# A change to a kernel

A Trainium2 kernel in Tile for eight cores. Each change is traced through the code before it is run; then its result is given, and at the end why.

## The inputs

From the reference program:

~~~python
kernel_name = 'mk_adaln_d1_jaxref_r4_0fc955'
~~~

The reference program's inputs, by name, type and shape, before any split over the cores:

~~~text
L0_attn_x: bfloat16 [2, 2048, 256]
L0_attn_ln_w: bfloat16 [256]
L0_attn_ln_b: bfloat16 [256]
L0_attn_f_W_in: bfloat16 [1024, 256]
L0_attn_f_W_conv: bfloat16 [512, 4]
L0_attn_f_b_conv: bfloat16 [512]
L0_attn_f_W_x: bfloat16 [48, 512]
L0_attn_f_W_dt: bfloat16 [512, 16]
L0_attn_f_b_dt: bfloat16 [512]
L0_attn_f_A_log: bfloat16 [512, 16]
L0_attn_f_D: bfloat16 [512]
L0_attn_f_W_out: bfloat16 [256, 512]
L0_attn_b_W_in: bfloat16 [1024, 256]
L0_attn_b_W_conv: bfloat16 [512, 4]
L0_attn_b_b_conv: bfloat16 [512]
L0_attn_b_W_x: bfloat16 [48, 512]
L0_attn_b_W_dt: bfloat16 [512, 16]
L0_attn_b_b_dt: bfloat16 [512]
L0_attn_b_A_log: bfloat16 [512, 16]
L0_attn_b_D: bfloat16 [512]
L0_attn_b_W_out: bfloat16 [256, 512]
L0_ffn_gate_w: bfloat16 [8, 256]
L0_ffn_w1: bfloat16 [8, 256, 256]
L0_ffn_b1: bfloat16 [8, 256]
L0_ffn_w2: bfloat16 [8, 256, 256]
L0_ffn_b2: bfloat16 [8, 256]
L0_ffn_w3: bfloat16 [8, 256, 256]
L0_ffn_b3: bfloat16 [8, 256]
L0_ffn_sw1: bfloat16 [512, 256]
L0_ffn_sw2: bfloat16 [512, 256]
L0_ffn_sw3: bfloat16 [256, 512]
L0_c: bfloat16 [2, 256]
L0_wmod: bfloat16 [256, 1536]
~~~

## The kernel

This version passes the check below. Parts that the changes do not touch are left out, as marked.

~~~python
import contextlib
import numpy as np
import concourse.bass as bass
import concourse.tile as tile
from concourse import mybir
F32 = mybir.dt.float32
BF16 = mybir.dt.bfloat16
AF = mybir.ActivationFunctionType
ALU = mybir.AluOpType
T, D, DI, NS, R = 2048, 256, 512, 8, 16
CH = 512
NCH = T // CH
# ... lines 13 to 15 left out
def _core_tables():
    eye = np.eye(128, dtype=np.float32)
# ... lines 18 to 28 left out
def kernel(tc, ins, outs):
# ... lines 30 to 33 left out
    G = lambda n: ins["L0_ffn_" + n]
# ... lines 35 to 41 left out
    eye_rev = np.concatenate([np.eye(128, dtype=np.float32), np.eye(128, dtype=np.float32)[::-1]], axis=1)
    cst = nc.inline_tensor(np.ascontiguousarray(eye_rev), name="eye_rev")
    ET = mybir.EngineType
    with contextlib.ExitStack() as es:
        cp = es.enter_context(tc.tile_pool(name="const", bufs=1))
        wk = es.enter_context(tc.tile_pool(name="work", bufs=2, reuse_waits="tile"))
        dp = es.enter_context(tc.tile_pool(name="dram", bufs=2, space=bass.MemoryType.DRAM))
        pm = es.enter_context(tc.tile_pool(name="pm", bufs=4, space=bass.MemoryType.PSUM))
        pb = es.enter_context(tc.tile_pool(name="pb", bufs=3, space=bass.MemoryType.PSUM))
        py = es.enter_context(tc.tile_pool(name="py", bufs=1, space=bass.MemoryType.PSUM))
        es.enter_context(tc.manual_schedule(engines={ET.PE, ET.Activation, ET.DVE, ET.Pool, ET.SP}))
        pro = tc.tile_pool(name="pro", bufs=1)
        pp = pro.__enter__()
        wide = [False]
        cnt = [0]
        def mm():
            if wide[0]:
                cnt[0] += 1
                if cnt[0] % 2:
                    return pb.tile([128, 512], F32, name="pd", tag="pd")
            return pm.tile([128, 512], F32, name="mm", tag="mm")
        xts = {}
        def load_x(c):
            xt = xts[c] = wk.tile([128, 4, 256], BF16, name="xt")
            for j in range(4):
                i = c * 4 + j
# ... lines 68 to 79 stand in the diff
        nc.scalar.dma_start(out=wmod[:, :, 0:512], in_=wm_in[:, :, 0:512])
        NV = 4 + 1 + 1 + 1 + NS
        vv, win, wxp, wdt, wou = {}, {}, {}, {}, {}
        r = lambda ap: ap.rearrange("(k p) f -> p k f", p=128)
        r1 = lambda ap: ap.rearrange("(k p o) -> p k o", p=128, o=1)
        for d in "fb":
            vv[d] = pp.tile([128, 4, NV], BF16, name="vec_" + d)
            win[d] = pp.tile([128, 8, 256], BF16, name="win_" + d)
            nc.scalar.dma_start(out=vv[d][:, :, 0:4], in_=r(P(d, "W_conv")[:, :]))
            nc.sync.dma_start(out=win[d][:, 0:4, :], in_=P(d, "W_in")[0:512, :].rearrange("(k p) f -> p k f", p=128))
        lnw = pp.tile([128, 2, 2], BF16, name="lnw")
        for i, n in enumerate(("ln_w", "ln_b")):
            nc.gpsimd.dma_start(out=lnw[:, :, i:i + 1], in_=ins["L0_attn_" + n][:].rearrange("(k p o) -> p k o", p=128, o=1))
        for d in "fb":
            t = vv[d]
            nc.gpsimd.dma_start(out=t[:, :, 4:5], in_=r1(P(d, "b_conv")[:]))
            wxp[d] = pp.tile([32, 512], BF16, name="wxp_" + d)
# ... lines 97 to 99 left out
        for d in "fb":
            t = vv[d]
            wdt[d] = pp.tile([128, 4, 16], BF16, name="wdt_" + d)
            nc.gpsimd.dma_start(out=wdt[d][:], in_=P(d, "W_dt")[:, :].rearrange("(k p) f -> p k f", p=128))
            nc.sync.dma_start(out=t[:, :, 5:6], in_=r1(P(d, "b_dt")[:]))
            nc.sync.dma_start(out=t[:, :, 6:7], in_=r1(P(d, "D")[:]))
            nc.sync.dma_start(out=t[:, :, 7:7 + NS], in_=r(P(d, "A_log")[:, bass.ds(nh * NS, NS)]))
            wou[d] = pp.tile([128, 2, 512], BF16, name="wou_" + d)
        nc.sync.dma_start(out=wmod[:, :, 512:1536], in_=wm_in[:, :, 512:1536])
        for d in "fb":
            nc.sync.dma_start(out=win[d][:, 4:8, :], in_=P(d, "W_in")[512:1024, :].rearrange("(k p) f -> p k f", p=128))
# ... lines 111 to 123 stand in the diff
            for _ in range(n):
                nc.tensor.matmul(warm[:], ones[:, 0:128], ones[:], start=True, stop=True)
        warm_pe(12)
        nc.gpsimd.memset(mhalf[:], -0.5)
        nc.gpsimd.affine_select(eye, ones[:, 0:128], pattern=[[1, 128]], compare_op=ALU.is_equal, fill=0.0, base=0, channel_multiplier=-1)
        nc.gpsimd.affine_select(rev, ones[:, 0:128], pattern=[[1, 128]], compare_op=ALU.is_equal, fill=0.0, base=-127, channel_multiplier=1)
        cS = cp.tile([128, 2, 3], BF16, name="cS")
        nc.scalar.activation(cS[:], cT[:], AF.Silu)
        ps = mm()
        for k in range(2):
            nc.tensor.matmul(ps[:], cS[:, k, 2:3].to_broadcast([128, 128]), wmod[:, k, 0:512], start=(k == 0), stop=(k == 1))
        sa_o = cp.tile([128, 256], F32, name="sa_o")
        ca_o = cp.tile([128, 256], F32, name="ca_o")
        nc.scalar.activation(ca_o[:], ps[:, 256:512], AF.Identity, bias=1.0)
        nc.scalar.copy(sa_o[:], ps[:, 0:256])
        def ln_stats(src, n, tagp):
            st = wk.tile([128, n, 6], F32, name="st", tag="st" + tagp)
            mv = wk.tile([128, n, 2], F32, name="mv", tag="mv" + tagp)
            for j in range(n):
                nc.vector.bn_stats(st[:, j, :], src[:, j, :])
                nc.vector.bn_aggr(mv[:, j, :], st[:, j, :])
            ve = wk.tile([128, n], F32, name="ve", tag="ve" + tagp)
            rs = wk.tile([128, n], F32, name="rs", tag="rs" + tagp)
            nc.gpsimd.tensor_scalar(ve[:], mv[:, :, 1], EPS, None, op0=ALU.add)
            nc.gpsimd.tensor_tensor(rs[:], ve[:], mhalf[:, 0:n], op=ALU.pow)
            return mv, rs
        def ln_norm(dst, src, mv, rs, n, act=False):
            if act:
                nb = wk.tile([128, n], F32, name="nb")
                nc.gpsimd.tensor_tensor(nb[:], mv[:, :, 0], rs[:], op=ALU.mult)
                nc.gpsimd.tensor_scalar(nb[:], nb[:], -1.0, None, op0=ALU.mult)
                yield
                yield
                for j in range(n):
                    nc.scalar.activation(dst[:, j, :], src[:, j, :], AF.Identity, scale=rs[:, j:j + 1], bias=nb[:, j:j + 1])
                return
            for j in range(n):
                nc.vector.tensor_scalar(dst[:, j, :], src[:, j, :], mv[:, j, 0:1], rs[:, j:j + 1], op0=ALU.subtract, op1=ALU.mult)
        def bc4(t, n):
            return t[:].unsqueeze(1).to_broadcast([128, n, 256])
# ... lines 164 to 200 left out
        def prep_rest():
# ... lines 202 to 204 left out
            for k in range(4):
                for s, d in enumerate("fb"):
                    nc.tensor.matmul(ps[:, k * 32:(k + 1) * 32], wxp[d][:, k * 128:(k + 1) * 128], (S0, S1)[s][0:32, 0:32], start=(s == 0), stop=(s == 1))
# ... lines 208 to 210 left out
            ps = mm()
            for k in range(4):
                for s, d in enumerate("fb"):
                    nc.tensor.matmul(ps[0:16, k * 128:(k + 1) * 128], wdt[d][:, k, :], (S0, S1)[s], start=(s == 0), stop=(s == 1))
            nc.gpsimd.memset(wdT[:], 0.0)
            nc.vector.tensor_copy(wdT[0:16, :], ps[0:16, :])
        def prep_z():
            for i in range(2):
                ps = mm()
                for k in range(4):
                    for s, d in enumerate("fb"):
                        nc.tensor.matmul(ps[:, k * 128:(k + 1) * 128], win[d][:, 4 + k, i * 128:(i + 1) * 128], (S0, S1)[s], start=(s == 0), stop=(s == 1))
                nc.scalar.copy(wzT[:, i, :], ps[:])
                yield
        def prep_out():
            Dh = cp.tile([128, 4, 1], F32, name="Dh")
            nc.gpsimd.tensor_scalar(Dh[:], vec[:, :, 6:7], h0, None, op0=ALU.mult)
            for k in range(4):
                nc.gpsimd.tensor_scalar(dD[:, k, :], eye, Dh[:, k, :], None, op0=ALU.mult)
        def prep_wo():
            for k in range(4):
                ps = mm()
                for i in range(2):
                    for s, d in enumerate("fb"):
                        nc.tensor.matmul(ps[:, i * 128:(i + 1) * 128], wou[d][:, i, k * 128:(k + 1) * 128], (S0, S1)[s], start=(s == 0), stop=(s == 1))
                nc.scalar.copy(woT[:, k, :], ps[:, 0:256])
                yield
        xnTs, fr = {}, {}
# ... lines 239 to 245 stand in the diff
                nc.gpsimd.memset(xnT[:, :, 0:3], 0.0)
            else:
# ... lines 248 to 262 stand in the diff
            yield from ln_norm(hn, h_, mv, rs, 4, act=c > 0)
            yield
            for k in range(2):
                ps = mm()
                for j in range(4):
                    nc.tensor.matmul(ps[:, j * 128:(j + 1) * 128], hn[:, j, k * 128:(k + 1) * 128], perm, start=True, stop=True)
                nc.scalar.activation(xnT[:, k, 3:3 + CH], ps[:], AF.Identity, scale=lnwf[:, k, 0:1], bias=lnwf[:, k, 1:2])
                yield
        def front(c):
            f = fr[c] = {}
            xnT = xnTs[c]
            xc = f["xc"] = wk.tile([128, 4, CH], BF16, name="xc")
            sz = f["sz"] = wk.tile([128, 4, CH], BF16, name="sz")
            dt = f["dt"] = wk.tile([128, 4, CH], BF16, name="dt")
            dtu = wk.tile([128, 4, CH], BF16, name="dtu", bufs=1)
            uT = f["uT"] = wk.tile([128, 4, 512], BF16, name="uT")
            Cb = f["Cb"] = wk.tile([128, 8, CH], BF16, name="Cb")
            dbc = wk.tile([128, CH], BF16, name="dbc", bufs=1)
            BT = wk.tile([128, 32], BF16, name="BT")
            bcd = dp.tile([8, CH], BF16, name="bcd")
            dB = f["dB"] = []
            pxc = {}
            def conv(k, h):
                if h == 0:
                    pxc[k] = mm()
                for n, (j, i) in enumerate((j, i) for j in range(2 * h, 2 * h + 2) for i in range(2)):
# ... lines 289 to 313 stand in the diff
                dB.append(t)
            def dtproj(k):
                ps = mm()
                nc.tensor.matmul(ps[:], wdT[:, k * 128:(k + 1) * 128], dbc[:], start=True, stop=True)
                nc.scalar.activation(dt[:, k, :], ps[:], AF.Softplus, bias=vec[:, k, 5:6])
            def u(k, eng):
                eng.tensor_tensor(dtu[:, k, :], dt[:, k, :], xc[:, k, :], op=ALU.mult)
            def uTk(k):
                ps = mm()
                for j in range(4):
                    nc.tensor.matmul(ps[:, j * 128:(j + 1) * 128], dtu[:, k, j * 128:(j + 1) * 128], eye, start=True, stop=True)
                nc.scalar.copy(uT[:, :, k * 128:(k + 1) * 128], ps[:].rearrange("p (j f) -> p j f", j=4))
            if c == 0:
                for k in range(4):
# ... lines 328 to 392 stand in the diff
                pass
        modf = cp.tile([128, 2, 2, 256], F32, name="modf")
        modb = cp.tile([128, 4, 2, 256], BF16, name="modb")
        modr = {}
        for b in range(2):
            for i, n in enumerate(("ca", "cb")):
                modr[n, b] = modf[:, i, b, :]
            for i, n in enumerate(("sa", "ga", "sb", "gb")):
                modr[n, b] = modb[:, i, b, :]
        def mods():
            mrow = pp.tile([2, 6, 256], F32, name="mrow")
            mrb = pp.tile([2, 6, 256], BF16, name="mrb")
            for f in range(3):
                ps = mm()
                for k in range(2):
                    nc.tensor.matmul(ps[0:2, :], cS[:, k, 0:2], wmod[:, k, f * 512:(f + 1) * 512], start=(k == 0), stop=(k == 1))
                for i in range(2):
                    m = 2 * f + i
                    nc.scalar.activation(mrow[:, m, :], ps[0:2, i * 256:(i + 1) * 256], AF.Identity, bias=1.0 if m in (1, 4) else 0.0)
                yield
            g_ = mrow[:, 2:6:3, :]
            t1 = pp.tile([2, 2, 256], F32, name="t1")
            t2 = pp.tile([2, 2, 256], F32, name="t2")
            nc.vector.tensor_scalar(t1[:], g_, 0.0, 2.0, op0=ALU.is_ge, op1=ALU.mult)
            nc.vector.tensor_scalar(t1[:], t1[:], 1.0, None, op0=ALU.subtract)
            nc.vector.tensor_tensor(t2[:], g_, t1[:], op=ALU.mult)
            nc.vector.scalar_tensor_tensor(g_, t2[:], 0.25, t1[:], op0=ALU.max, op1=ALU.mult)
            yield
            nc.scalar.copy(mrb[:], mrow[:])
            mdf = dp.tile([2, 6, 256], F32, name="mdf")
            mdb = dp.tile([2, 6, 256], BF16, name="mdb")
            nc.sync.dma_start(out=mdf[:], in_=mrow[:])
            nc.sync.dma_start(out=mdb[:], in_=mrb[:])
            for i, m in enumerate((1, 4)):
                nc.sync.dma_start(out=modf[:, i, :, :], in_=mdf[:, m, :].unsqueeze(0).to_broadcast([128, 2, 256]))
            for i, m in enumerate((0, 2, 3, 5)):
                nc.sync.dma_start(out=modb[:, i, :, :], in_=mdb[:, m, :].unsqueeze(0).to_broadcast([128, 2, 256]))
            yield
        g0 = lnpart(0)
# ... lines 432 to 437 stand in the diff
        run(g0)
        prep_rest()
        warm_pe(4)
        g0 = front(0)
        for v in g0:
            if v == "go":
                break
        nc.scalar.activation(negA[:], vec[:, :, 7:7 + NS], AF.Exp)
        nc.vector.tensor_scalar(negA[:], negA[:], -1.0, None, op0=ALU.mult)
        prep_out()
        ffw, K = {}, {}
        def ffn_loads(fp):
            for n in ("w1", "w3", "w2"):
                ffw[n] = fp.tile([128, 2, 2048], BF16, name=n + "T")
                nc.sync.dma_start_transpose(out=ffw[n][:], in_=G(n)[:, :, :].rearrange("e r c -> (e r) c"))
            for n in ("sw1", "sw2"):
                ffw[n] = fp.tile([128, 2, 512], BF16, name=n + "T")
                nc.sync.dma_start_transpose(out=ffw[n][:], in_=G(n)[:, :])
            ffw["sw3"] = fp.tile([128, 4, 256], BF16, name="sw3T")
# ... lines 457 to 467 stand in the diff
                xd = K["xd", rd] = fp.tile([128, 2, 256], BF16, name="xd%d" % rd)
                for b in range(2):
                    if rd == 0:
                        off = b * T + 512 + pid * 128
                    else:
# ... lines 473 to 482 stand in the diff
            nc.scalar.copy(K["gwT"][:], ps[:, 32:48].rearrange("p (k e) -> p k e", k=2))
            yield
            for rd in range(2):
                xd = K["xd", rd]
                h1 = K["h1", rd] = fp.tile([128, 2, 256], F32, name="h1_%d" % rd)
                mv, rs = ln_stats(xd, 2, "f")
# ... lines 489 to 491 left out
                yield from ln_norm(h1, xd, mv, rs, 2)
                yield
                for b in range(2):
                    nc.gpsimd.tensor_tensor(h1[:, b, :], h1[:, b, :], modr["ca", b], op=ALU.mult)
                    nc.gpsimd.tensor_tensor(h1[:, b, :], h1[:, b, :], modr["sa", b], op=ALU.add)
                    yield
        ALLC = [list(range(8))]
        def a2a(fp, rd):
            rcv = fp.tile([128, 8, 256], BF16, name="rcv", tag="rcv")
            with tc.collective(replica_groups=ALLC, shared_outs=[rcv[:]], sems=1) as cc:
                (rs_,) = cc.sems
                inc = cc.remote_dma_broadcast_einops(rcv[:], snd[rd][:], remote_sem=rs_, rearrange="R p S c -> S p R c")
                cc.wait_inc(rs_, inc, acquire=[rcv[:]])
# ... lines 505 to 511 stand in the diff
                for i in range(4):
                    nc.tensor.matmul(ps[:, 0:256], rev if i >= 2 else eye, rcv[:, 4 * b + i, :], start=(i == 0), stop=(i == 3))
                nc.vector.scalar_tensor_tensor(h1[:, b, :], ps[:, 0:256], 0.5, h1[:, b, :], op0=ALU.mult, op1=ALU.add)
                nc.vector.tensor_tensor(h1[:, b, :], h1[:, b, :], modr["ga", b], op=ALU.mult)
                nc.vector.tensor_tensor(x1[:, b, :], xd[:, b, :], h1[:, b, :], op=ALU.add)
                yield
            mv, rs = ln_stats(x1, 2, "f")
            yield
            yield
            yield from ln_norm(h1, x1, mv, rs, 2)
            for b in range(2):
                nc.vector.tensor_tensor(h1[:, b, :], h1[:, b, :], modr["cb", b], op=ALU.mult)
                nc.vector.tensor_tensor(h2[:, b, :], h1[:, b, :], modr["sb", b], op=ALU.add)
            yield
            h2T = fp.tile([128, 2, 256], BF16, name="h2T")
            ps = mm()
            for k in range(2):
                for b in range(2):
# ... lines 530 to 535 stand in the diff
                for k in range(2):
                    nc.tensor.matmul(ps[:, b * 8:(b + 1) * 8], h2T[:, k, b * 128:(b + 1) * 128], K["gwT"][:, k, :], start=(k == 0), stop=(k == 1))
            nc.vector.tensor_copy(lg[:], ps[:, 0:16].rearrange("p (g e) -> p g e", g=2))
            yield
# ... lines 540 to 591 stand in the diff
                    o2 = p2[:, m * 256:(m + 1) * 256]
                    for i in range(2):
                        nc.tensor.matmul(o2, ffw["w2"][:, i, e * 256 + m * 128:e * 256 + (m + 1) * 128], hs[:, i, :], start=(i == 0), stop=(i == 1))
                    nc.scalar.activation(x2[:, m, :], o2, AF.Identity, bias=K["b12"][:, 2 + m, e:e + 1])
                p3 = mm()
                for m in range(2):
                    o3 = p3[:, m * 256:(m + 1) * 256]
                    nc.tensor.matmul(o3, K["b3d"][:, e, m * 128:(m + 1) * 128], mskT[:], start=True, stop=False)
# ... lines 600 to 645 stand in the diff
            e, pr = last
            nc.tensor.matmul(yacc[:], eye, pr, start=False, stop=True)
            yo = wk.tile([128, 4, 256], BF16, name="yo", tag="h_", bufs=1)
            yT = yo[:, 0:2, :].rearrange("p a b -> p (a b)")
            ot = yo[:, 2:4, :]
            nc.scalar.copy(yT, yacc[:])
            yield
            for b in range(2):
                ps = mm()
                for m in range(2):
                    nc.tensor.matmul(ps[:, m * 128:(m + 1) * 128], yT[:, m * 256 + b * 128:m * 256 + (b + 1) * 128], eye, start=True, stop=True)
                nc.vector.tensor_tensor(h1[:, b, :], ps[:, 0:256], modr["gb", b], op=ALU.mult)
                nc.vector.tensor_tensor(ot[:, b, :], h1[:, b, :], x1[:, b, :], op=ALU.add)
            yield
            every = dp.tile([8, 128, 512], BF16, name="every")
# ... lines 661 to 665 left out
            for b in range(2):
                o = lambda a, n: out[b, a:a + n, :].rearrange("(s p) c -> s p c", p=128)
                ee = every[:, :, b * 256:(b + 1) * 256]
                q = nc.sync if rd == 0 else (nc.sync, nc.scalar)[b]
                if rd == 0:
# ... lines 671 to 675 left out
        def out_proj(c, yg):
            for j in range(4):
                i = c * 4 + j
                ps = mm()
                for k in range(4):
                    nc.tensor.matmul(ps[:, 0:256], yg[:, k, j * 128:(j + 1) * 128], woT[:, k, :], start=(k == 0), stop=(k == 3))
                rd = 0 if 4 <= i < 12 else 1
                s = (i - 4) if rd == 0 else (i if i < 4 else i - 8)
                slot = s + dr_v * (7 - 2 * s)
                nc.scalar.copy(snd[rd][:, bass.ds(slot, 1), :], ps[:, 0:256].unsqueeze(1))
                yield
        fpx = {}
        def background(c):
            if c == 0:
                load_x(2)
                a = lnpart(1)
                for v in a:
                    yield v
                yield from front(1)
# ... lines 695 to 704 stand in the diff
            if c == 0:
                yield from prep_z()
                yield from g0
                yield from mods()
                yield from prep_wo()
                pro.__exit__(None, None, None)
                fpx["p"] = es.enter_context(tc.tile_pool(name="ffn", bufs=1, reuse_waits="tile"))
# ... lines 712 to 718 stand in the diff
                load_x(3)
                for _ in range(3):
                    yield
                yield from lnpart(3)
# ... lines 723 to 729 stand in the diff
            return u // 32, (u // 8) % 4, u % 8
        def emit_exp(u):
            c, k, n = unit(u)
            dA = dAs[u] = wk.tile([128, CH], F32, name="dA", bufs=LE + 1)
            nc.scalar.activation(dA[:], fr[c]["dt"][:, k, :], AF.Exp, scale=negA[:, k, n:n + 1])
# ... lines 735 to 746 stand in the diff
            if n % 2:
                on_dve = c < NCH - 1 and k % 2 == 1 and n == 7
                hc = wk.tile([128, 2, CH], BF16, name="hc", bufs=3)
# ... lines 750 to 756 stand in the diff
                c, k, n = unit(v)
                if kind == "acc":
                    if n == 1:
                        yps[c, k] = py.tile([128, CH], F32, name="yp", tag="yp")
                        nc.tensor.matmul(yps[c, k][:], dD[:, k, :], fr[c]["xc"][:, k, :], start=True, stop=False)
# ... lines 762 to 783 stand in the diff
        for u in range(3):
            emit_exp(u)
            nexp[0] += 1
        for u in range(LD):
            emit_dB(u)
        bg = sd = iter(())
        for u in range(NU):
            c = u // 32
            if u % 32 == 0:
                run(bg)
# ... lines 794 to 804 stand in the diff
            advance(bg)
            advance(sd)
        u = NU
        while todo:
            emit_due(u)
            u += 1
        run(bg)
# ... lines 812 to 815 stand in the diff
~~~

## The check

Each version is built for the chip and then run in the instruction-level simulator with its race detector on. The run must end, and the outputs must be finite and agree with the reference within bounds. A version can fail by a data race, a semaphore race, a deadlock, NaN or inf, wrong values, a read of memory that it has not written, or a refusal by the build. The simulator fills memory that was never written with NaN and refuses most reads of bytes that still belong to an earlier tile. Tile gives a tile its slot at its first write; tiles of one tag take their slots in the order in which the code first writes them, while other ready work may be reordered; a deadlock over slots is found when the kernel is built.

## Change 1, to the kernel above

~~~diff
--- before.py
+++ after.py
@@ -68,12 +68,12 @@
                 off = b_own * T + i * 128 + dr * (1920 - 256 * i)
                 nc.sync.dma_start(out=xt[:, j, :], in_=xf[bass.ds(off, 128), :])
         load_x(0)
-        cT = cp.tile([128, 2, 3], BF16, name="cT")
+        cT = pp.tile([128, 2, 3], BF16, name="cT")
         c_in = ins["L0_c"]
         for k in range(2):
             nc.scalar.dma_start(out=cT[:, k, 0:2], in_=c_in[:, k * 128:(k + 1) * 128].rearrange("b p -> p b"))
             nc.sync.dma_start(out=cT[:, k, 2:3], in_=c_in[bass.ds(b_own, 1), k * 128:(k + 1) * 128].rearrange("b p -> p b"))
-        sel_f = cp.tile([128, 388], F32, name="sel_f")
+        sel_f = pp.tile([128, 388], F32, name="sel_f")
         nc.sync.dma_start(out=sel_f[:], in_=tab[bass.ds(pid, 1), :, :].rearrange("o p f -> (o p) f"))
         wmod = pp.tile([128, 2, 1536], BF16, name="wmod")
         wm_in = ins["L0_wmod"][:, :].rearrange("(k p) f -> p k f", p=128)
@@ -111,13 +111,14 @@
         load_x(1)
         for d in "fb":
             nc.sync.dma_start(out=wou[d][:], in_=P(d, "W_out")[:, :].rearrange("(k p) f -> p k f", p=128))
-        sel = cp.tile([128, 384], BF16, name="sel")
-        perm, S0, S1 = sel[:, 0:128], sel[:, 128:256], sel[:, 256:384]
+        sel = pp.tile([128, 384], BF16, name="sel")
+        perm_t = cp.tile([128, 128], BF16, name="perm")
+        perm, S0, S1 = perm_t[:], sel[:, 128:256], sel[:, 256:384]
         m0, m1, h0 = sel_f[:, 384:385], sel_f[:, 385:386], sel_f[:, 386:387]
         er = cp.tile([128, 256], BF16, name="er")
         eye, rev = er[:, 0:128], er[:, 128:256]
         mhalf = cp.tile([128, 4], F32, name="mhalf")
-        ones = pp.tile([128, 512], BF16, name="ones")
+        ones = ones_k = cp.tile([128, 512], BF16, name="ones")
         nc.vector.memset(ones[:], 1.0)
         warm = py.tile([128, 512], F32, name="warm", tag="yp")
         def warm_pe(n):
@@ -239,7 +240,6 @@
         def lnpart(c):
             xt = xts[c]
             hn = wk.tile([128, 4, 256], BF16, name="hn", bufs=1)
-            hf = wk.tile([128, 4, 256], F32, name="hf", bufs=1)
             h_ = wk.tile([128, 4, 256], BF16, name="h_", bufs=1)
             xnT = xnTs[c] = wk.tile([128, 2, 3 + CH], BF16, name="xnT", bufs=3)
             if c == 0:
@@ -248,15 +248,25 @@
                 nc.gpsimd.tensor_copy(xnT[:, :, 0:3], xnTs[c - 1][:, :, CH:CH + 3])
             mv, rs = ln_stats(xt, 4, "a")
             yield
-            yield
-            yield from ln_norm(hn, xt, mv, rs, 4, act=c > 0)
             yield "D"
-            eng = nc.vector if c == 0 else nc.gpsimd
-            eng.tensor_tensor(hf[:], hn[:], bc4(ca_o, 4), op=ALU.mult)
-            eng.tensor_tensor(h_[:], hf[:], bc4(sa_o, 4), op=ALU.add)
             if c > 0:
-                for _ in range(4):
-                    yield
+                yield
+            if c == 0:
+                for j in range(4):
+                    hf = wk.tile([128, 2, 256], F32, name="hf", bufs=1)[:, 0, :]
+                    nc.vector.scalar_tensor_tensor(hf, xt[:, j, :], mv[:, j, 0:1], ca_o[:], op0=ALU.subtract, op1=ALU.mult)
+                    nc.vector.scalar_tensor_tensor(h_[:, j, :], hf, rs[:, j:j + 1], sa_o[:], op0=ALU.mult, op1=ALU.add)
+            else:
+                yield from ln_norm(hn, xt, mv, rs, 4, act=True)
+                yield
+                for j in range(0, 4, 2):
+                    hf = wk.tile([128, 2, 256], F32, name="hf", bufs=1)
+                    nc.gpsimd.tensor_tensor(hf[:], hn[:, j:j + 2, :], bc4(ca_o, 2), op=ALU.mult)
+                    yield
+                    nc.gpsimd.tensor_tensor(h_[:, j:j + 2, :], hf[:], bc4(sa_o, 2), op=ALU.add)
+                    yield
+                yield
+                yield
             mv, rs = ln_stats(h_, 4, "b")
             yield
             yield
@@ -289,25 +299,29 @@
                     nc.tensor.matmul(pxc[k][:], wxT[:, i, j, k * 128:(k + 1) * 128], xnT[:, i, j:j + CH], start=(h == 0 and n == 0), stop=(h == 1 and n == 3))
             def silu_x(k):
                 nc.scalar.activation(xc[:, k, :], pxc.pop(k)[:], AF.Silu, bias=vec[:, k, 4:5])
-            def zproj(k):
-                ps = mm()
+            def zmm(k):
+                ps = pxc[4 + k] = mm()
                 for i in range(2):
                     nc.tensor.matmul(ps[:], wzT[:, i, k * 128:(k + 1) * 128], xnT[:, i, 3:3 + CH], start=(i == 0), stop=(i == 1))
+            def silu_z(k):
+                ps = pxc.pop(4 + k)
                 nc.scalar.activation(sz[:, k, :], ps[:], AF.Silu)
             def xproj():
-                ps = mm()
+                ps = pxc["x"] = mm()
                 for k in range(4):
                     nc.tensor.matmul(ps[:], wpT[:, k, 0:128], xc[:, k, :], start=(k == 0), stop=(k == 3))
-                nc.vector.tensor_copy(dbc[:], ps[:])
+            def xevac():
+                nc.vector.tensor_copy(dbc[:], pxc.pop("x")[:])
                 nc.sync.dma_start(out=bcd[:], in_=dbc[16:24, :])
                 for g in range(2):
                     nc.sync.dma_start(out=Cb[:, g * 4:g * 4 + 4, :], in_=bcd[g * 4:g * 4 + 4, :].unsqueeze(0).to_broadcast([128, 4, CH]))
             def bproj():
-                ps = mm()
+                ps = pxc["b"] = mm()
                 for j in range(4):
                     for k in range(4):
                         nc.tensor.matmul(ps[:, j * 8:(j + 1) * 8], xc[:, k, j * 128:(j + 1) * 128], wpT[:, k, 128:136], start=(k == 0), stop=(k == 3))
-                nc.vector.tensor_copy(BT[:], ps[:, 0:32])
+            def bevac():
+                nc.vector.tensor_copy(BT[:], pxc.pop("b")[:, 0:32])
             def diag(j):
                 t = wk.tile([128, NS, 128], BF16, name="diag", bufs=8)
                 nc.gpsimd.affine_select(t[:], BT[:, j * 8:(j + 1) * 8].unsqueeze(2).to_broadcast([128, NS, 128]), pattern=[[0, NS], [1, 128]], compare_op=ALU.is_equal, fill=0.0, base=0, channel_multiplier=-1)
@@ -328,65 +342,72 @@
                     conv(k, 0)
                     conv(k, 1)
                     silu_x(k)
+                xproj()
                 bproj()
-                xproj()
+                xevac()
+                bevac()
                 for j in range(4):
                     diag(j)
                 for k in range(4):
                     dtproj(k)
-                for k in range(4):
-                    u(k, nc.vector)
+                u(0, nc.vector)
                 uTk(0)
+                f["dt_ok"], f["uT_ok"] = True, 3
                 yield "go"
                 for k in range(1, 4):
+                    u(k, nc.vector)
                     uTk(k)
                     yield
                 yield "hold"
-                for k in range(4):
-                    zproj(k)
-                    if k % 2:
-                        yield
+                for k in range(0, 4, 2):
+                    zmm(k)
+                    zmm(k + 1)
+                    yield
+                    silu_z(k)
+                    silu_z(k + 1)
                 yield "free"
                 return
             for k in range(3):
                 for h in range(2):
                     conv(k, h)
                     yield
+            yield
             yield "hold"
             for k in range(3):
                 silu_x(k)
+            zmm(0)
             conv(3, 0)
             yield
             conv(3, 1)
+            zmm(1)
+            silu_z(0)
             yield
             silu_x(3)
-            zproj(0)
-            zproj(1)
-            yield
-            zproj(2)
-            zproj(3)
+            silu_z(1)
+            zmm(2)
+            zmm(3)
+            yield
+            silu_z(2)
+            silu_z(3)
+            xproj()
             bproj()
             yield
-            xproj()
-            diag(0)
+            xevac()
+            bevac()
             yield
             for k in range(4):
                 dtproj(k)
-            diag(1)
+            f["dt_ok"] = True
             yield "free"
-            u(0, nc.gpsimd)
-            u(1, nc.gpsimd)
-            yield
-            u(2, nc.gpsimd)
-            u(3, nc.gpsimd)
-            yield
-            yield
-            yield
-            yield
+            for k in range(4):
+                u(k, nc.gpsimd)
+                yield
+            for j in range(4):
+                diag(j)
+                yield
             for k in range(4):
                 uTk(k)
-                if k < 2:
-                    diag(2 + k)
+                f["uT_ok"] = k
                 yield
         def run(g):
             for _ in g:
@@ -432,6 +453,7 @@
         while next(g0) != "D":
             pass
         nc.vector.tensor_copy(sel[:], sel_f[:, 0:384])
+        nc.vector.tensor_copy(perm, sel_f[:, 0:128])
         pc = prep_conv()
         next(g0)
         pc()
@@ -457,11 +479,12 @@
             nc.sync.dma_start_transpose(out=ffw["sw3"][:], in_=G("sw3")[:, :])
             K["b3d"] = fp.tile([128, 8, 256], BF16, name="b3d")
             nc.gpsimd.memset(K["b3d"][:], 0.0)
+            K["e"] = fp.tile([128, 2, 8], F32, name="ebase")
+            nc.gpsimd.memset(K["e"][:], float(np.e))
             K["msk"] = fp.tile([128, 2, 128], BF16, name="msk")
             nc.gpsimd.memset(K["msk"][:], 0.0)
-            K["bn"] = fp.tile([8, 3, 256], BF16, name="bn")
-            for i, n in enumerate(("b1", "b2", "gate_w")):
-                nc.sync.dma_start(out=K["bn"][:, i, :], in_=G(n)[:, :])
+            K["wgt"] = fp.tile([128, 2, 128], BF16, name="wgt")
+            nc.gpsimd.memset(K["wgt"][:], 0.0)
             for e in range(8):
                 nc.sync.dma_start(out=K["b3d"][e:e + 1, e, :], in_=G("b3")[e:e + 1, :])
             for rd in range(2):
@@ -473,10 +496,15 @@
                         off = b * T + pid * 128 + b_own * 1024
                     nc.sync.dma_start(out=xd[:, b, :], in_=xf[bass.ds(off, 128), :])
         def ffn_prep(fp):
+            bn = wk.tile([128, 4, 256], BF16, name="bn", tag="h_", bufs=1)
+            for i, n in enumerate(("b1", "b2", "gate_w")):
+                nc.sync.dma_start(out=bn[0:8, i, :], in_=G(n)[:, :])
+            for _ in range(4):
+                yield
             ps = mm()
             for i in range(3):
                 for k in range(2):
-                    nc.tensor.matmul(ps[:, (2 * i + k) * 8:(2 * i + k + 1) * 8], K["bn"][:, i, k * 128:(k + 1) * 128], eye[0:8, 0:8], start=True, stop=True)
+                    nc.tensor.matmul(ps[:, (2 * i + k) * 8:(2 * i + k + 1) * 8], bn[0:8, i, k * 128:(k + 1) * 128], eye[0:8, 0:8], start=True, stop=True)
             K["b12"] = fp.tile([128, 4, 8], F32, name="b12")
             K["gwT"] = fp.tile([128, 2, 8], BF16, name="gwT")
             nc.scalar.copy(K["b12"][:], ps[:, 0:32].rearrange("p (k e) -> p k e", k=4))
@@ -505,7 +533,7 @@
             return rcv
         def ffn(fp, rd, rcv):
             xd, h1 = K["xd", rd], K["h1", rd]
-            x1 = wk.tile([128, 4, 256], F32, name="x1", tag="hf", bufs=1)[:, 0:2, :]
+            x1 = wk.tile([128, 2, 256], F32, name="x1", tag="hf", bufs=1)
             h2 = fp.tile([128, 2, 256], BF16, name="h2")
             for b in range(2):
                 ps = mm()
@@ -530,6 +558,21 @@
                     nc.tensor.matmul(ps[:, k * 256 + b * 128:k * 256 + (b + 1) * 128], h2[:, b, k * 128:(k + 1) * 128], eye, start=True, stop=True)
             nc.scalar.copy(h2T[:], ps[:].rearrange("p (k t) -> p k t", k=2))
             yield
+            gz = wk.tile([128, 4, 256], BF16, name="gz", tag="hn", bufs=1)
+            xpb = wk.tile([128, 4, 512], BF16, name="xpb", tag="uT")
+            spend = []
+            def shared_mm(k):
+                ps = mm()
+                for h, n in enumerate(("sw1", "sw2")):
+                    for i in range(2):
+                        nc.tensor.matmul(ps[:, h * 256:(h + 1) * 256], ffw[n][:, i, k * 128:(k + 1) * 128], h2T[:, i, :], start=(i == 0), stop=(i == 1))
+                spend.append((k, ps))
+            def shared_act():
+                for k, ps in spend:
+                    s1 = fp.tile([128, 256], BF16, name="s1", bufs=2)
+                    nc.scalar.activation(s1[:], ps[:, 0:256], AF.Silu)
+                    nc.vector.tensor_tensor(gz[:, k, :], ps[:, 256:512], s1[:], op=ALU.mult)
+                spend.clear()
             lg = fp.tile([128, 2, 8], F32, name="lg")
             ps = mm()
             for b in range(2):
@@ -540,52 +583,59 @@
             mx = fp.tile([128, 2, 8], F32, name="mx")
             ex = fp.tile([128, 2, 8], F32, name="ex")
             msk = K["msk"]
-            wgt = fp.tile([128, 2, 8], BF16, name="wgt")
+            wgt = K["wgt"]
             sm = fp.tile([128, 2], F32, name="sm")
-            nm = fp.tile([128, 2], F32, name="nm")
+            if rd:
+                for k in range(2):
+                    shared_mm(k)
             for b in range(2):
                 nc.vector.max(mx[:, b, :], lg[:, b, :])
-            nc.vector.tensor_scalar(nm[:], mx[:, :, 0], -1.0, None, op0=ALU.mult)
             for b in range(2):
-                nc.scalar.activation(ex[:, b, :], lg[:, b, :], AF.Exp, bias=nm[:, b:b + 1], accum_out=sm[:, b:b + 1])
+                nc.vector.tensor_scalar(ex[:, b, :], lg[:, b, :], mx[:, b, 0:1], None, op0=ALU.subtract)
                 nc.vector.tensor_scalar(msk[:, b, 0:8], lg[:, b, :], mx[:, b, 1:2], None, op0=ALU.is_ge)
-            yield
+            nc.gpsimd.tensor_tensor(ex[:], K["e"][:], ex[:], op=ALU.pow)
+            yield
+            yield
+            nc.vector.tensor_reduce(sm[:], ex[:], axis=mybir.AxisListType.X, op=ALU.add)
             nc.vector.reciprocal(sm[:], sm[:])
             for b in range(2):
-                nc.vector.scalar_tensor_tensor(wgt[:, b, :], ex[:, b, :], sm[:, b:b + 1], msk[:, b, 0:8], op0=ALU.mult, op1=ALU.mult)
+                nc.vector.scalar_tensor_tensor(wgt[:, b, 0:8], ex[:, b, :], sm[:, b:b + 1], msk[:, b, 0:8], op0=ALU.mult, op1=ALU.mult)
             mskT = fp.tile([128, 256], BF16, name="mskT")
             ps = mm()
             for b in range(2):
                 nc.tensor.matmul(ps[:, b * 128:(b + 1) * 128], msk[:, b, :], eye, start=True, stop=True)
             nc.vector.tensor_copy(mskT[:], ps[:, 0:256])
-            yield
-            gz = wk.tile([128, 4, 256], BF16, name="gz", tag="hn", bufs=1)
-            xsb = wk.tile([128, 4, 512], BF16, name="xsb", tag="xc")
+            xsb = [wk.tile([128, 4, 512], BF16, name="xsb", tag="xc") for _ in range(1 + rd)]
             hsb = wk.tile([128, 4, 512], BF16, name="hsb", tag="sz")
-            xpb = wk.tile([128, 4, 512], BF16, name="xpb", tag="uT")
-            v4 = lambda t, i: t[:, i, :].rearrange("p (m t) -> p m t", m=2)
-            def shared(k):
-                ps = mm()
-                for h, n in enumerate(("sw1", "sw2")):
-                    for i in range(2):
-                        nc.tensor.matmul(ps[:, h * 256:(h + 1) * 256], ffw[n][:, i, k * 128:(k + 1) * 128], h2T[:, i, :], start=(i == 0), stop=(i == 1))
-                s1 = fp.tile([128, 256], BF16, name="s1", bufs=2)
-                nc.scalar.activation(s1[:], ps[:, 0:256], AF.Silu)
-                nc.vector.tensor_tensor(gz[:, k, :], ps[:, 256:512], s1[:], op=ALU.mult)
+            v4 = lambda t, i: t[:, i % 4, :].rearrange("p (m t) -> p m t", m=2)
+            xsl = lambda e: v4(xsb[e // 4 if rd else 0], e)
+            if not rd:
+                wrow = dp.tile([8, 256], BF16, name="wrow")
+                wT = fp.tile([8, 256], BF16, name="wT")
+                ps = mm()
+                for b in range(2):
+                    nc.tensor.matmul(ps[:, b * 128:(b + 1) * 128], wgt[:, b, :], eye, start=True, stop=True)
+                nc.vector.tensor_copy(wT[:], ps[0:8, 0:256])
+                nc.sync.dma_start(out=wrow[:], in_=wT[:])
+                wbc = wk.tile([128, 8, 256], BF16, name="wbc", tag="dt")
+                nc.sync.dma_start(out=wbc[:], in_=wrow[:].unsqueeze(0).to_broadcast([128, 8, 256]))
             def scale(e):
-                wb = mm()
-                for b in range(2):
-                    nc.tensor.matmul(wb[:, b * 128:(b + 1) * 128], wgt[:, b, e:e + 1].to_broadcast([128, 128]), eye, start=True, stop=True)
-                nc.vector.tensor_tensor(v4(xsb, e % 4), wb[:, 0:256].unsqueeze(1).to_broadcast([128, 2, 256]), h2T[:], op=ALU.mult)
+                if rd:
+                    wb = mm()
+                    for b in range(2):
+                        nc.tensor.matmul(wb[:, b * 128:(b + 1) * 128], wgt[:, b, e:e + 1].to_broadcast([128, 128]), eye, start=True, stop=True)
+                    nc.vector.tensor_tensor(xsl(e), wb[:, 0:256].unsqueeze(1).to_broadcast([128, 2, 256]), h2T[:], op=ALU.mult)
+                else:
+                    nc.gpsimd.tensor_tensor(xsl(e), wbc[:, e, :].unsqueeze(1).to_broadcast([128, 2, 256]), h2T[:], op=ALU.mult)
             def up(e):
-                xs, hs = v4(xsb, e % 4), v4(hsb, e % 4)
+                xs, hs = xsl(e), v4(hsb, e)
                 ps = mm()
                 for m in range(2):
                     for i in range(2):
                         nc.tensor.matmul(ps[:, m * 256:(m + 1) * 256], ffw["w1"][:, i, e * 256 + m * 128:e * 256 + (m + 1) * 128], xs[:, i, :], start=(i == 0), stop=(i == 1))
                     nc.scalar.activation(hs[:, m, :], ps[:, m * 256:(m + 1) * 256], AF.Silu, bias=K["b12"][:, m, e:e + 1])
             def down(e):
-                xs, hs = v4(xsb, e % 4), v4(hsb, e % 4)
+                xs, hs = xsl(e), v4(hsb, e)
                 p2 = mm()
                 x2 = v4(xpb, e % 2)
                 for m in range(2):
@@ -600,46 +650,70 @@
                     for i in range(2):
                         nc.tensor.matmul(o3, ffw["w3"][:, i, e * 256 + m * 128:e * 256 + (m + 1) * 128], xs[:, i, :], start=False, stop=(i == 1))
                 pr = xpb[:, 2 + e % 2, :]
-                nc.vector.tensor_tensor(pr, p3[:], xpb[:, e % 2, :], op=ALU.mult)
+                if rd:
+                    nc.vector.tensor_tensor(pr, p3[:], xpb[:, e % 2, :], op=ALU.mult)
+                else:
+                    x3 = wk.tile([128, CH], BF16, name="x3", tag="dbc", bufs=1)
+                    nc.scalar.copy(x3[:], p3[:])
+                    nc.gpsimd.tensor_tensor(pr, x3[:], xpb[:, e % 2, :], op=ALU.mult)
                 return pr
             def acc(e, pr):
                 nc.tensor.matmul(yacc[:], eye, pr, start=(e == 0), stop=False)
-            for e in range(4):
-                scale(e)
-                yield
-            yield "hold"
-            for k in range(4):
-                shared(k)
-                if k % 2:
-                    yield
-            for e in range(4):
-                up(e)
-                if e % 2:
-                    yield
-            yield "free"
             yacc = (py if rd else pm).tile([128, 512], F32, name="yacc", tag="yp" if rd else "mm")
-            last = None
-            for e in range(4):
+            last = []
+            def step(e):
                 pr = down(e)
                 if last:
-                    acc(*last)
-                last = (e, pr)
-                yield
-                scale(e + 4)
-                yield
-            yield "hold"
-            for e in range(4, 8):
-                up(e)
-                if e % 2:
-                    yield
-            yield "free"
-            for e in range(4, 8):
-                pr = down(e)
-                acc(*last)
-                last = (e, pr)
-                yield
-                if e % 2:
-                    yield
+                    acc(*last.pop())
+                last.append((e, pr))
+            if rd:
+                shared_act()
+                for k in range(2, 4):
+                    shared_mm(k)
+                for e in range(3):
+                    scale(e)
+                shared_act()
+                up(0)
+                for e in range(8):
+                    if e + 3 < 8:
+                        scale(e + 3)
+                    if e + 1 < 8:
+                        up(e + 1)
+                    step(e)
+            else:
+                for _ in range(3):
+                    yield
+                for e in range(4):
+                    scale(e)
+                    yield
+                yield "hold"
+                shared_mm(0)
+                shared_mm(1)
+                yield
+                shared_act()
+                shared_mm(2)
+                shared_mm(3)
+                yield
+                shared_act()
+                for e in range(4):
+                    up(e)
+                    if e == 1:
+                        yield
+                yield "free"
+                for e in range(4):
+                    step(e)
+                    scale(e + 4)
+                    yield
+                yield "hold"
+                for e in range(4, 8):
+                    up(e)
+                    if e == 5:
+                        yield
+                yield "free"
+                for e in range(4, 8):
+                    step(e)
+                    yield
+            last = last[0]
             for m in range(2):
                 for k in range(4):
                     nc.tensor.matmul(yacc[:, m * 256:(m + 1) * 256], ffw["sw3"][:, k, m * 128:(m + 1) * 128], gz[:, k, :], start=False, stop=False)
@@ -695,10 +769,10 @@
             elif c < NCH - 1:
                 yield from front(c + 1)
             else:
-                for _ in range(9):
+                for _ in range(11):
                     yield
                 rcv = a2a(fpx["p"], 0)
-                for _ in range(6):
+                for _ in range(4):
                     yield
                 yield from ffn(fpx["p"], 0, rcv)
         def side(c):
@@ -712,7 +786,7 @@
                 ffn_loads(fpx["p"])
                 yield from lnpart(2)
                 return
-            for _ in range(5):
+            for _ in range(7):
                 yield
             yield from out_proj(c - 1, ygs[c - 1])
             if c == 1:
@@ -723,7 +797,7 @@
             if c == 2:
                 yield from ffn_prep(fpx["p"])
         NU = NCH * 32
-        LE, LD = 7, 2
+        LE, LD = 8, 2
         pds, dAs, hhs, yps, ygs = {}, {}, {}, {}, {}
         todo = []
         def unit(u):
@@ -735,12 +809,13 @@
         def emit_dB(u):
             c, k, n = unit(u)
             pd = pds[u] = pb.tile([128, CH], F32, name="pd", tag="pd")
+            nc.tensor.matmul(pd[:], eye, ones_k[:], start=True, stop=True)
             for j in range(4):
                 nc.tensor.matmul(pd[:, j * 128:(j + 1) * 128], fr[c]["uT"][:, j, k * 128:(k + 1) * 128], fr[c]["dB"][j][:, n, :], start=True, stop=True)
         def emit_scan(u):
             c, k, n = unit(u)
             if n % 2 == 0:
-                hhs[u // 2] = wk.tile([128, 2, CH], BF16, name="hh", bufs=3)
+                hhs[u // 2] = wk.tile([128, 2, CH], BF16, name="hh", bufs=4)
             hh = hhs[u // 2]
             init = 0.0 if c == 0 else car[:, k, n:n + 1]
             nc.vector.tensor_tensor_scan(hh[:, n % 2, :], dAs.pop(u)[:], pds.pop(u)[:], initial=init, op0=ALU.mult, op1=ALU.add)
@@ -750,7 +825,7 @@
                 (nc.vector if on_dve else nc.gpsimd).tensor_tensor(hc[:], hh[:], fr[c]["Cb"][:, n - 1:n + 1, :], op=ALU.mult)
                 if c < NCH - 1:
                     nc.scalar.copy(car[:, k, n - 1:n + 1], hh[:, :, CH - 1])
-                todo.append((u + 3, "acc", u, hc))
+                todo.append((u + 5, "acc", u, hc))
         def emit_due(u):
             while todo and todo[0][0] <= u:
                 _, kind, v, t = todo.pop(0)
@@ -762,22 +837,29 @@
                     for q in range(2):
                         nc.tensor.matmul(yps[c, k][:], eye, t[:, q, :], start=False, stop=(n == 7 and q == 1))
                     if n == 7:
-                        todo.append((u + 1, "gate", v, None))
+                        todo.insert(0, (u + 1, "gate", v, None))
                 else:
                     if k == 0:
                         ygs[c] = wk.tile([128, 4, CH], BF16, name="yg", bufs=1)
                     nc.vector.tensor_tensor(ygs[c][:, k, :], yps[c, k][:], fr[c]["sz"][:, k, :], op=ALU.mult)
         nexp = [0]
         hold = [False]
+        bgs = [None]
         def advance(g):
             v = next(g, None)
             if v == "hold":
                 hold[0] = True
             elif v == "free":
                 hold[0] = False
+        def ready(c, key, v):
+            return fr.get(c, {}).get(key, -1) >= v
+        def need(c, key, v):
+            while not ready(c, key, v):
+                advance(bgs[0])
         def exps(u):
             n = 0
-            while nexp[0] < NU and (nexp[0] <= u or (not hold[0] and n < 2 and nexp[0] <= u + LE)):
+            while nexp[0] < NU and (nexp[0] <= u or (not hold[0] and n < 2 and nexp[0] <= u + LE and ready(nexp[0] // 32, "dt_ok", 1))):
+                need(nexp[0] // 32, "dt_ok", 1)
                 emit_exp(nexp[0])
                 nexp[0] += 1
                 n += 1
@@ -794,11 +876,10 @@
                 run(sd)
                 hold[0] = False
                 bg, sd = background(c), side(c)
-            if u % 32 == 32 - LE and c < NCH - 1:
-                run(bg)
-                hold[0] = False
+                bgs[0] = bg
             exps(u + 1)
             if u + LD < NU:
+                need((u + LD) // 32, "uT_ok", unit(u + LD)[1])
                 emit_dB(u + LD)
             emit_scan(u)
             emit_due(u)
@@ -812,4 +893,7 @@
         wide[0] = True
         run(out_proj(NCH - 1, ygs[NCH - 1]))
         rcv = a2a(fpx["p"], 1)
+        hot = mm()
+        for _ in range(20):
+            nc.tensor.matmul(hot[:], eye, ones_k[:], start=True, stop=True)
         run(ffn(fpx["p"], 1, rcv))
~~~

### Trace

1. Hunks in order.
   - `cT`, `sel_f` and `sel` move from `cp` to `pp`. `perm` becomes its own `cp` tile, and `ones` (also `ones_k`) moves to `cp`.
   - `lnpart`: `hf` shrinks to [128,2,256] F32. Chunk 0 uses two fused DVE instructions per j, and later chunks use Pool in halves.
   - `front`: matmuls are split from their evacuations (`zmm`/`silu_z`, `xproj`/`xevac`, `bproj`/`bevac`). The flags `dt_ok` and `uT_ok` are new, and yields move.
   - A `perm` copy is added.
   - `ffn_loads`/`ffn_prep`: `K["e"]` and `K["wgt"]` are added, and `bn` moves to tag `h_`.
   - `ffn`: `x1` tag `hf`; shared part split; exp replaced by Pool `pow`; `wbc` on tag `dt`, `x3` on tag `dbc`, two `xsb` tiles in rd 1; a new order per rd.
   - Background and side yield counts change. `LE` goes 7 to 8, `hh` bufs 3 to 4, acc delay 3 to 5, and the gate is inserted at the front of `todo`.
   - `need`/`ready` replace the forced `run(bg)`. There is a dummy matmul in `emit_dB` and 20 `hot` matmuls.

2. Do the moved tiles outlive `pro`? It closes in `side(0)` after `prep_wo()`. The printed readers of `S0`/`S1` (`prep_rest`, `prep_z`, `prep_wo`) and of `h0` (`prep_out`) come earlier, and `cT` feeds only `cS`. Uses of `m0`, `m1` are in left-out lines. `perm` is read by later `lnpart` calls, but is a `cp` tile, written by `nc.vector.tensor_copy(perm, sel_f[:, 0:128])` after "D" and before chunk 0's matmul. `ones_k` stays in `cp`, after `nc.vector.memset(ones[:], 1.0)`.

3. `lnpart(0)` computes (x-mean)·ca, then ·rs + sa, the same function as before. `hf` has bufs=1; each of its four tiles is written and read on DVE before the next write. For c > 0 each half is likewise read on Pool before the next half's tile. `x1` comes after `lnpart(3)`, which `run(sd)` finishes at u=64.

4. PSUM tag `mm`, four banks: can a held tile block its own release? In `front(c)`, three conv tiles are held while the side stream takes one inline, so 4. After `silu_x(0..2)`, the live ones are `pxc[4]` and `pxc[3]`; after `zmm(1)` three, then `silu_z(0)` frees one. `zmm(2)`, `zmm(3)` follow two evacuations, and `xproj`, `bproj` follow `silu_z(2)`, `silu_z(3)`. The side stream still has a bank. In rd 0 `yacc` + `p2` + `p3` make 3. No release is placed behind a tile needing it.

5. dA has 9 slots, yet `exps(u + 1)` may emit exp(u+9) before `emit_scan(u)`: ten live. Exp(u+9) on ScalarE waits for scan(u), emitted later on DVE. A cycle needs scan(u), or DVE work emitted ahead of it, to wait for ScalarE work behind that exp. Between the two stand only `need(..., "uT_ok", ...)`, first able to advance anything at u=30, and `emit_dB(u + LD)`, whose matmuls are on PE.
   - If chunk 1 has no `dt_ok`, `ready` holds `nexp` at 32. The newest exp is 31, whose slot was freed by scan(22), so `xevac` and `bevac` on DVE meet no blocked exp.
   - If `dt_ok` is set, advancing emits `u` and `diag` on Pool and `uTk` on PE and ScalarE, nothing on DVE. Scan(30) needs pd(30), queued on PE earlier.

   Neither branch closes a cycle.

6. Can `need` spin for ever? At u=30 `bgs[0]` is `background(0)`, which contains `front(1)`; it sets `f["uT_ok"] = k` after the diags. Chunk 0 claims 3 before `uTk(1..3)` are written. These come from the side stream at u=2, 3, 4, and dB(8), the first with k=1, is emitted at u=6. Chunks 2 and 3 are in `background(1)` and `background(2)`. At u=94 chunk 3 is met, and `nexp < NU` stops the last chunk.

7. New delays. An odd u's acc comes at u+5 and its gate at u+6. hc tiles of u, u+2, u+4 fill three slots; hc(u+6) follows acc(u). For yp, the gate of k−1 (v=8k−1) is at 8k+5 and the next dD matmul (v=8k+1) at 8k+6, so bufs=1 holds. `todo.insert(0, ...)` leaves a head with due time u+1, so it fires next trip.
   For yg in chunk 3, the last chunk-2 gate is at 101, `out_proj(2)` at 103 to 106, and the next yg write at 109. `a2a` runs after 11 yields, at 107, so `snd[0]` is complete.

8. `front(c+2)` reuses xc and sz slots. Its `silu_x(0)` is the ninth advance, u=+8 in the chunk, later than the old chunk's gate at +5.

9. `emit_dB`: the dummy writes 512 columns with start=True, then four matmuls with start=True write 128 each. The Trainium skill's PSUM page says a first matmul overwrites its output, and that matmuls complete in order. The four pieces cover all 512 columns, so no ones survive.

10. Slots borrowed by ffn rd 0. `wbc`, `xsb`, `hsb`, `xpb` take chunk 2's slots of dt, xc, sz, uT; chunk 3 has the others, and ffn starts at u=111, after chunk 2's last gate. `wbc` is 8·256·2 = 4096 bytes, as is dt. In rd 1 the two `xsb` tiles need both xc slots: chunk 3's last xc reads and rd 0's ffn are emitted before. `bn` takes `h_` in `side(2)`; rows 0:8 and i = 0..2 are written by DMA and exactly those are read.

11. Softmax. `ex` = lg − max is at most 0; `K["e"]` is memset over all [128,2,8], so pow gives e^ex in (0,1]. `tensor_reduce` yields [128,2] in fp32. `wgt` columns 8..127 are zeroed, so the transposing matmul reads no unwritten bytes; `ps[0:8, 0:256]` holds the weights. Pool operands (`x3`, `xpb`, `wbc`, `h2T`, `ex`) are all in SBUF, as the Trainium skill's GPSIMD page requires.

12. Order of experts. Rd 0: `scale(e + 4)` overwrites xs slot e after `step(e)` read it, and `up(4..7)` follows. Rd 1: eight xs slots are never reused; `up(e + 1)` overwrites hs of e−3, already consumed. `pr` of e shares a slot with e−2, whose acc was emitted in step(e−1). yacc starts at e=0 and ends with `last[0]` = (7, pr). `hot` is only written, and its bank is released.

13. Space, from printed and inferable sizes: wk grows 2048 (dA) + 2048 (hh) − 2048 (hf), and cp and ffn shrink by about 1.5 KB, so after `pro` closes growth is near 0.5 KB. While `pro` is open growth is about 2.3 KB. The full total is not formed, since parts are left out.

14. Weighing. No fault survives. The riskiest new access is the dA run-ahead with `need` placed between exp and scan; the `ready(nexp[0] // 32, "dt_ok", 1)` guard closes it. The residue is the left-out uses of `m0`, `m1`, the unformed space total, and timing subtleties of slot release. The forecast is a pass.

Verdict before the run: it passes the check (chance of passing: 82 in 100).

### Result

The version passed the check.

## Why change 1 passed

A near version deadlocked:

~~~text
concourse.bass_interp.DeadlockException: Deadlock detected!
Tile yp_892 (needed by I-893, InstMatmult from kernel.py::831) is waiting for a slot of tag 'yp' (without tag= or offset=, a tile's tag is its name) of pool 'py' (bufs=1); all of that tag's slots are held by yp_722.
Tile hc_914 (needed by I-915, InstTensorTensor from kernel.py::820) is waiting for a slot of tag 'hc' (without tag= or offset=, a tile's tag is its name) of pool 'work' (bufs=3); all of that tag's slots are held by hc_778, hc_819, hc_868.
If the tiles on a line above must be live at the same time, raise bufs= for their tag or give some of them another tag.
[cut]
~~~

From that version to this one (the hunks that bear on the fault; 8 others are left out):

~~~diff
--- before.py
+++ after.py
@@ -833,5 +838,5 @@
                         nc.tensor.matmul(yps[c, k][:], eye, t[:, q, :], start=False, stop=(n == 7 and q == 1))
                     if n == 7:
-                        todo.append((u + 1, "gate", v, None))
+                        todo.insert(0, (u + 1, "gate", v, None))
                 else:
                     if k == 0:
~~~

The easiest place to break is the single `yp` slot once acc runs at `u + 5`. For an odd v with n=7, acc(v) is emitted at v+5, when acc(v+2) and acc(v+4) are already in `todo`. Acc(v+2) has n=1, so it writes a new yp, and that slot is freed only by the gate of v. `todo.insert(0, (u + 1, "gate", v, None))` emits the gate at v+6, before acc(v+2) at v+7.

The near version appended the gate. `emit_due` tests only `todo[0]`, so the gate waited behind acc(v+4) until v+9. At v+7 the `dD` matmul on PE waited for yp, and acc(v+2) stayed behind it, holding its hc. The multiply at v+8 wanted a fourth hc while v+2, v+4 and v+6 held three.

When k is odd and `c < NCH - 1`, `on_dve` puts that n=7 multiply on DVE, ahead of the gate in order. This closes the cycle. The message fits: yp_892 waits on yp_722, and hc_914 on hc_778, hc_819, hc_868. The message does not name the engine of hc_914, but the code does: the state first arises at v=7, and v+8 is then unit 15, with k=1, n=7 and c=0, for which `on_dve` is true.

The original's `u + 3` emitted the appended gate at v+5, before hc could run out. The deciding rule, that under `manual_schedule` a listed engine keeps code order and a slot waits for its last reader, comes from the code and the message.

On a chip. No chip run of this version is shown, and a pass in the simulator leaves that open.

The trace in hindsight. The forecast was right. Step 7 decided it: the gate at 8k+5, the next `dD` matmul at 8k+6, and hc(u+6) after acc(u), all three confirmed on recount. It rested on `todo.insert`, although step 14 ranked the dA run-ahead as the riskiest access, where the near run shows the gate's place in `todo` to be what broke. The pass settles, for this build, the space total left unformed in step 13 and the slot-release doubt in step 14. The uses of `m0` and `m1` in step 2 stay on left-out lines, without a failure seen.

To carry over. When the delay of a deferred queue that tests only its head is lengthened, check that the entry which frees a bufs=1 slot is emitted before the entry that claims it again, or at least ahead of any work on its own in-order engine that waits for slots held up behind that claim.
